# A change to a kernel

A Trainium2 kernel in raw Bass. Each change is traced through the code before it is run; then its result is given, and at the end why.

## The inputs

From the reference program:

~~~python
kernel_name = 'mk_metaformer_d1_conv_nchw1024_r4_504821'
~~~

The reference program's inputs, by name, type and shape:

~~~text
x: float32 [8, 256, 16, 16]
L0_conv_w1: float32 [8, 8]
L0_conv_b1: float32 [8]
L0_conv_gn_gamma: float32 [8]
L0_conv_gn_beta: float32 [8]
L0_conv_w_dw: float32 [8, 1, 3, 3]
L0_conv_b_dw: float32 [8]
L0_conv_w_pw: float32 [8, 8]
L0_conv_b_pw: float32 [8]
L0_conv_w_fp: float32 [8, 8]
L0_conv_b_fp: float32 [8]
L0_ffn_Wg: float32 [256, 8]
L0_ffn_W1: float32 [8, 256, 1024]
L0_ffn_b1: float32 [8, 1024]
L0_ffn_W2: float32 [8, 1024, 256]
L0_ffn_b2: float32 [8, 256]
~~~

## The kernel

This version passes the check below. Parts that the changes do not touch are left out, as marked.

~~~python
from contextlib import ExitStack
import numpy as np
import concourse.bass as bass
from concourse import mybir
ALU = mybir.AluOpType
ACT = mybir.ActivationFunctionType
AX_X = mybir.AxisListType.X
F32 = mybir.dt.float32
F16 = mybir.dt.float16
I32 = mybir.dt.int32
U32 = mybir.dt.uint32
U8 = mybir.dt.uint8
P = 128
B, C, H, W = 8, 256, 16, 16
PX = H * W
NTOK = B * PX
NBLK = NTOK // P
CG = 8
# ... lines 19 to 24 left out
TAPS = 3
E, F, TOP_K = 8, 1024, 2
DC, FC = C // P, F // P
SLOTS_MOST = NTOK * TOP_K
TILES = SLOTS_MOST // P + E - 1
TCOL = TILES + 1
TROWS = NTOK + P
EPS_C, EPS_G = 1e-6, 1e-5
XS, WS, HS, GS = 64.0, 256.0, 16.0, 16384.0
LOW = -3e38
PIECE = DC * F
EXPERT = 4 * PIECE
EARLY = 4
FIRST = SLOTS_MOST // P // E
QUARTERS = 4
NQ = E * QUARTERS
QF = F * DC // 2
NSTG = 4
QUARTERS_FIRST = QUARTERS
QUARTERS_AHEAD = QUARTERS + 1
# ... lines 45 to 51 stand in the diff
TINY = 1e-30
def _columns(widths):
    at, out = 0, {}
    for name, n in widths:
        out[name] = slice(at, at + n)
        at += n
    return out, at
CONST, NCONST = _columns([("ident", P), ("blocks", P), ("resize", H), ("own", CG),
                          ("tiles", TCOL), ("before", E * E), ("steps", NBLK), ("token", NBLK), ("rev", E),
                          ("spare", 1), ("minusrow", 1), ("spread", P), ("dft", DC * NMIX)])
C16, NC16 = _columns([("ident", P), ("earlier", P), ("ones", P), ("bias", P), ("iota", P), ("tiles", TCOL)])
PAR, NPAR = _columns([("w1", CG), ("wpw", CG), ("wdw", 9), ("b1", 1), ("gamma", 1), ("beta", 1),
                      ("bdw", 1), ("bpw", 1), ("bfp", 1), ("betarow", CG), ("wfp", CG * CG),
                      ("bpwrow", P), ("wg", HALVES * E), ("b1e", E * FC)])
def build(nc, x_tok, const, const16, params, w1, w2, b2, out):
    with ExitStack() as ctx:
        def sb(name, shape, dt=F32):
# ... lines 69 to 75 stand in the diff
        stg = late[:, 2 * (E - EARLY) * PIECE:].rearrange("p (s n) -> p s n", n=QF)
        xln_tok = late[:, 0:NBLK * C].rearrange("p (k c) -> p k c", c=C)
        o = NBLK * C
        xln_pad = late[:, o:o + NT * PAD * PAD].rearrange("p (t h w) -> p t h w", h=PAD, w=PAD)
        o += NT * PAD * PAD
        gated = late[:, o:o + NT * PX].rearrange("p (t n) -> p t n", n=PX)
# ... lines 82 to 88 stand in the diff
        xt = sb("xt", [P, NBLK, C])
        fb = sb("fb", [P, 6144])
        cst = sb("cst", [P, NCONST])
        c16 = sb("c16", [P, NC16], F16)
        par = sb("par", [P, NPAR])
        b2t = sb("b2t", [P, NBIAS, C])
        b1t = sb("b1t", [P, NBIAS, FC])
        perm = sb("perm", [P, E], U32)
        def view(at, n, dt=F32):
            v = fb[:, at:at + n]
            return v if dt is F32 else v.bitcast(dt)
        tapw = view(1024, TAPS * 96).rearrange("p (k m) -> p k m", m=96)
        coefw = view(1312, 4 * P).rearrange("p (t m) -> p t m", m=P)
        shifted = [view(at, 512) for at in (1824, 2336, 0, 512)]
        rf = view(2848, 2 * 512).rearrange("p (s n) -> p s n", s=2)
        xc = rf
        sq = view(3872, 2 * 2 * NF).rearrange("p (s n) -> p s n", s=2)
# ... lines 106 to 120 stand in the diff
        hlo = view(4608, F, F16).rearrange("p (s n) -> p s n", s=2)
        yb = view(5632, 2 * C).rearrange("p (s n) -> p s n", s=2)
        bn6 = sb("bn6", [P, NBLK, 6])
        mv = sb("mv", [P, NBLK, 2])
# ... lines 125 to 129 left out
        eps_c, eps_g = eps[:, 0:1], eps[:, 1:2]
        ones_row = sb("ones_row", [1, NT])
        w1d = view(5472, P)
        wpwd = sb("wpwd", [P, P])
        wfpd = view(5600, P)
# ... lines 135 to 142 left out
        r3 = view(5728, NT * 3).rearrange("p (t a) -> p t a", a=3)
        q3 = view(5776, NT * 6).rearrange("p (t a b) -> p t a b", a=3, b=2)
        s9 = late[:, o:o + NT * 9].rearrange("p (t a b) -> p t a b", a=3, b=3)
        dwm = sb("dwm", [P, NT])
        s2r = sb("s2r", [NT, 4, P])
        s2s = sb("s2s", [NT, 2, 16])
        s2c = sb("s2c", [P, NT])
        coef = sb("coef", [P, NT])
        bterm = sb("bterm", [P, NT])
# ... lines 152 to 159 stand in the diff
        sel16 = sb("sel16", [P, NBLK, E], F16)
# ... lines 161 to 172 stand in the diff
        gates = sb("gates", [P, TCOL])
# ... lines 174 to 180 stand in the diff
            return ps[:, 5 + s, :]
        const_in = sem("const_in")
        x_in = [sem(f"x_in{i}") for i in range(4)]
        stg_in = [sem(f"stg_in{i}") for i in range(NSTG)]
        bias_in = [sem(f"bias_in{i}") for i in range(NBIAS)]
        perm_done = sem("perm_done")
        spare_set = sem("spare_set")
        t_out = sem("t_out")
        xn_out = sem("xn_out")
        hi_done = sem("hi_done")
        x_logit_mm = sem("x_logit_mm")
        lo_done = sem("lo_done")
        dve_step = sem("dve_step")
        pad_zero = sem("pad_zero")
        ln_done = sem("ln_done")
        eps_set = sem("eps_set")
        var_c = sem("var_c")
        dev_c = sem("dev_c")
# ... lines 199 to 205 stand in the diff
        dft_done = sem("dft_done")
        sq_done = sem("sq_done")
        mag_done = sem("mag_done")
        root_done = sem("root_done")
# ... lines 210 to 224 left out
        map_done = sem("map_done")
        sig_done = sem("sig_done")
        z_done = sem("z_done")
        zt_done = sem("zt_done")
# ... lines 229 to 237 stand in the diff
        sel_done = sem("sel_done")
        prefix_mm = sem("prefix_mm")
        pay_done = sem("pay_done")
        hot_done = sem("hot_done")
        table_mm = sem("table_mm")
        table_done = sem("table_done")
        spare_zero = sem("spare_zero")
        g_in = [sem(f"g_in{i}") for i in range(UNROLL)]
        add_out = sem("add_out")
        xT_mm = sem("xT_mm")
        xT_done = sem("xT_done")
        l1_mm = sem("l1_mm")
# ... lines 250 to 255 left out
        def quarter(h, part):
            at, q = h // QUARTERS * EXPERT, h % QUARTERS
            if q < DC:
# ... lines 259 to 266 left out
        def staged(h):
            piece = stg[:, h % NSTG, :]
            return piece if h % QUARTERS < DC else piece.rearrange("p (f d) -> p f d", d=C)
        w1_dram = w1.rearrange("e (c p) f -> e p c f", p=P)
        w2_dram = w2.rearrange("e (c p) d -> e p c d", p=P)
        out_rows = out[0:NTOK, :].rearrange("(k p) c -> p k c", p=P)
        xn_dram = xn_rows[0:NTOK, :].rearrange("(k p) c -> p k c", p=P)
        x_dram = x_tok.rearrange("(k p) c -> p k c", p=P)
        col = lambda name, k=0: par[:, PAR[name].start + k:PAR[name].start + k + 1]
        cc = lambda name: cst[:, CONST[name]]
# ... lines 277 to 279 left out
        def _(sp):
            sp.dma_start(x_t := xt[:, 0:4, :], x_dram[:, 0:4, :]).then_inc(x_in[0], 16)
            sp.dma_start(par[:, :], params).then_inc(const_in, 16)
            sp.dma_start(cst[:, :], const).then_inc(const_in, 16)
            sp.dma_start(c16[:, :], const16).then_inc(const_in, 16)
            for q in range(1, 4):
# ... lines 286 to 292 stand in the diff
                    sp.reg_load(expert, perm[0:1, h // QUARTERS:h // QUARTERS + 1].bitcast(I32))
                e = sp.snap(expert, min_val=0, max_val=E - 1)
                if h >= NSTG:
                    sp.wait_ge(lo_done, h - NSTG + 1)
                q = h % QUARTERS
                if q < DC:
                    src = w1_dram[bass.ds(e, 1), :, q, :].rearrange("e p f -> (e p) f")
                else:
                    n = FC // 2
                    src = w2_dram[bass.ds(e, 1), :, (q - DC) * n:(q - DC + 1) * n, :].rearrange("e p c d -> (e p) c d")
                sp.dma_start(staged(h), src).then_inc(stg_in[h % NSTG], 16)
            tile_place, tile_expert = sp.alloc_register("tile_place"), sp.alloc_register("tile_expert")
            def biases(i):
                sp.reg_load(tile_place, texp[0:1, i:i + 1])
                at = sp.snap(tile_place, min_val=0, max_val=E - 1)
                sp.reg_load(tile_expert, perm[0:1, bass.ds(at, 1)].bitcast(I32))
                e = sp.snap(tile_expert, min_val=0, max_val=E - 1)
                if i >= NBIAS:
                    sp.wait_ge(y_done, i - NBIAS + 1)
                sp.dma_start(b1t[:, i % NBIAS, :], params[:, bass.ds(e * FC + PAR["b1e"].start, FC)])\
                    .then_inc(bias_in[i % NBIAS], 16)
# ... lines 314 to 332 stand in the diff
            for h in range(NSTG, quarters_at(0)[-1] + NSTG + 1):
                load(h)
            for n in range(1, TILES):
                if n + NBIAS - 1 < TILES:
                    biases(n + NBIAS - 1)
                for h in quarters_at(n):
                    if h + NSTG < NQ:
                        load(h + NSTG)
            sp.wait_ge(add_out, 16 * TILES)
        @block.gpsimd
# ... lines 343 to 363 stand in the diff
                    pool.wait_ge(padded, POOL_PADS)
                    pool.wait_ge(tr_copied, B)
                g.tensor_tensor(
                    out=gated[:, t].rearrange("p (h w) -> p h w", w=W), in0=xln_pad[:, t, 1:1 + H, 1:1 + W],
                    in1=sg[:, t, 0:H].unsqueeze(2).broadcast_to([P, H, W]), op=ALU.mult).then_inc(gate_row, 1)
            for t in range(DVE_GATES, NT):
                pool.wait_ge(gate_row, t + 1)
                gv = gated[:, t].rearrange("p (h w) -> p h w", w=W)
                g.tensor_tensor(out=gv, in0=gv, in1=sg[:, t, H:H + W].unsqueeze(1).broadcast_to([P, H, W]),
                                op=ALU.mult).then_inc(gate_col, 1)
            for u in range(NT // 2):
# ... lines 375 to 377 left out
                    pool.wait_ge(map_done, u - 1)
                for s in range(2):
                    t = 2 * u + s
                    g.tensor_tensor(
# ... lines 382 to 389 stand in the diff
            pool.wait_ge(xn_out, 16 * B)
            def gather(i):
                g = i % UNROLL
                if i >= UNROLL:
                    pool.wait_ge(xT_mm, i - (UNROLL - 1))
                nc.gpsimd.indirect_dma_start(
                    out=xg[:, g, :], out_offset=None, in_=xn_rows,
                    in_offset=bass.IndirectOffsetOnAxis(ap=idx[:, i:i + 1].bitcast(U32), axis=0),
                ).then_inc(g_in[g], 16)
            def add(i):
# ... lines 400 to 402 left out
                nc.gpsimd.indirect_dma_start(
                    out=out, out_offset=bass.IndirectOffsetOnAxis(ap=idx[:, i:i + 1].bitcast(U32), axis=0),
                    in_=yb[:, i % 2, :], in_offset=None, compute_op=ALU.add).then_inc(add_out, 16)
            for i in range(LEAD):
                gather(i)
            for i in range(TILES + LEAD):
# ... lines 409 to 413 left out
        def _(act):
            def split_hi(h):
                act.wait_ge(stg_in[h % NSTG], 16 * (h // NSTG + 1))
                nc.scalar.activation(quarter(h, 0), staged(h), ACT.Copy, scale=WS).then_inc(hi_done, 1)
            def deviation(dst, var, eps, done):
                nc.scalar.activation(dst, var, ACT.Sqrt, bias=eps[:, 0:1]).then_inc(done, 1)
# ... lines 420 to 425 left out
            for b in range(B):
# ... lines 427 to 435 left out
                nc.scalar.activation(xc[:, b % 2, :], ps[:, b % 2, :], ACT.Copy).then_inc(tr_copied, 1)
# ... lines 437 to 455 left out
            for g in range(2):
                n = NT // 2
                nc.scalar.activation(sg[:, g * n:(g + 1) * n, :],
                                     ps[:, 4, g * 256:(g + 1) * 256].rearrange("p (t n) -> p t n", t=n),
                                     ACT.Sigmoid, bias=col("b1"), scale=1.0 / H).then_inc(gate_sig, 1)
# ... lines 461 to 469 left out
            deviation(grs[:, :], gmv[:, :, 1], eps_g, dev_g)
            def sigmoids(u):
                act.wait_ge(map_done, u + 1)
                for t in (2 * u, 2 * u + 1):
                    if t == 0:
                        act.wait_ge(coef_done, 5)
                    if t >= 2:
# ... lines 477 to 513 stand in the diff
                if n >= 2:
                    act.wait_ge(h_done, n - 1)
                for f in range(FC):
                    a = nc.scalar.activation(hid[:, s, f * P:(f + 1) * P], h_ps(s)[:, f * P:(f + 1) * P],
                                             ACT.Gelu_apprx_tanh, bias=b1t[:, n % NBIAS, f:f + 1],
                                             scale=1.0 / (XS * WS))
                a.then_inc(gelu_done, 1)
        @block.tensor
        def _(pe):
            ident = cc("ident")
            dft = cc("dft").rearrange("p (c n) -> p c n", c=DC)
# ... lines 525 to 567 left out
            pe.wait_ge(tr_copied, B)
# ... lines 569 to 597 left out
            pe.transpose(ps[:, 5, 256:256 + NT], s2r[:, 2, :], ident[0:NT, 0:NT]).then_inc(small_mm, 1)
            taps(4)
            pe.wait_ge(small_ready, 5)
            pe.matmul(ps[:, 5, 288:288 + NT], cc("blocks"), bterm[:, :], start=True, stop=True).then_inc(small_mm, 1)
            taps(5)
            def back(b):
# ... lines 604 to 618 left out
                if b == B - 1:
# ... lines 620 to 626 left out
            for b in range(B - 2, B):
                back(b)
            pe.wait_ge(sel_done, 1)
            ones16, before16 = c16[:, C16["ones"]], c16[:, C16["earlier"]]
            selv = sel16[:, :, :].rearrange("p k e -> p (k e)")
            pre = ps[:, 5, 0:(NBLK + 1) * E].rearrange("p (k e) -> p k e", e=E)
            pe.matmul(pre[:, 0:NBLK, :], before16, sel16[:, :, :], start=True, stop=False, skip_group_check=True)
            for k in range(NBLK):
                n = NBLK - k
                m = pe.matmul(pre[:, k + 1:NBLK + 1, :], ones16,
# ... lines 637 to 657 stand in the diff
                pe.reg_load(expert[n % UNROLL], texp[0:1, n:n + 1])
            def piece(e, at, n):
                return wbytes[:, bass.ds(e * (2 * EXPERT) + 2 * at, 2 * n)].bitcast(F16)
            def step(n):
# ... lines 662 to 667 stand in the diff
                if two:
                    e2 = pe.snap(expert[(n - 2) % UNROLL], min_val=0, max_val=E - 1)
                if n < 2:
                    pe.wait_ge(xT_done, n + 1)
                else:
                    pe.wait_ge(h_done, n - 1)
                for f in range(FC):
                    for c in range(DC if one else 0):
                        pe.lower_ap(piece(e1, c * F + f * P + P - 1, 1))
                        pe.lower_ap(piece(e1, PIECE + c * F + f * P + P - 1, 1))
                    if two:
                        pe.lower_ap(piece(e2, 2 * PIECE + f * 2 * C, 2 * C))
                    for c in range(DC if one else 0):
# ... lines 681 to 683 left out
                        pe.matmul(dst, hi, xT[:, s, c * P:(c + 1) * P], start=(c == 0 and f % 4 == 0), stop=False,
                                  skip_group_check=True)
                        pe.matmul(dst, hi, xT[:, s, (2 + c) * P:(3 + c) * P], start=False, stop=False,
                                  skip_group_check=True)
                        m = pe.matmul(dst, lo, xT[:, s, c * P:(c + 1) * P], start=False, stop=(c == DC - 1),
                                      skip_group_check=True)
                        if (f, c) == (FC - 1, DC - 1):
                            m.then_inc(l1_mm, 1)
                    if two:
                        w = piece(e2, 2 * PIECE + f * 2 * C, 2 * C)
                        hi = piece(e2, 2 * PIECE + f * 2 * C, C)
                        pe.matmul(y_ps(s), hhi[:, s, f * P:(f + 1) * P], w, start=(f == 0), stop=False)
                        m = pe.matmul(y_ps(s)[:, 0:C], hlo[:, s, f * P:(f + 1) * P], hi, start=False,
# ... lines 697 to 699 left out
                    if f == 1 and n + 1 < TILES:
                        turn(n + 1)
                    if f == FC // 2 and n + 1 < TILES:
# ... lines 703 to 710 stand in the diff
            v = nc.vector
            steps = [0]
            def link(ins):
                steps[0] += 1
                ins.then_inc(dve_step, 1)
                dve.wait_ge(dve_step, steps[0])
            def split_lo(h):
                dve.wait_ge(hi_done, h + 1)
                v.scalar_tensor_tensor(out=quarter(h, 1), in0=staged(h), scalar=WS, in1=quarter(h, 0),
                                       op0=ALU.mult, op1=ALU.subtract).then_inc(lo_done, 1)
            def diag(dst, row):
                return v.tensor_tensor(out=dst.rearrange("p (g c) -> p g c", c=CG),
                                       in0=cc("blocks").rearrange("p (g c) -> p g c", c=CG),
                                       in1=row.unsqueeze(1).broadcast_to([P, P // CG, CG]), op=ALU.mult)
            v.memset(eps_c, EPS_C)
            v.memset(eps_g, EPS_G).then_inc(eps_set, 1)
            v.memset(ones_row[:, :], 1.0)
            v.memset(w1d[:, :], 1.0 / C).then_inc(small_ready, 1)
            def stats_c(b):
                if b % 2 == 0:
                    dve.wait_ge(x_in[b // 2], 16)
                for k in (2 * b, 2 * b + 1):
                    ins = v.bn_stats(bn6[:, k, :], xt[:, k, :])
                link(ins)
                for k in (2 * b, 2 * b + 1):
                    ins = v.bn_aggr(mv[:, k, :], bn6[:, k, :])
                ins.then_inc(var_c, 1)
            def norm_c(b):
                dve.wait_ge(dev_c, b + 1)
                link(v.reciprocal(rstd[:, 2 * b:2 * b + 2], dev[:, 2 * b:2 * b + 2]))
                for k in (2 * b, 2 * b + 1):
                    ins = v.tensor_scalar(xln_tok[:, k, :], xt[:, k, :], mv[:, k, 0:1], rstd[:, k:k + 1],
                                          ALU.subtract, ALU.mult)
                ins.then_inc(ln_done, 1)
            def power(t):
                dve.wait_ge(sq_done, t + 1)
                if t == 0:
                    dve.wait_ge(spare_set, 32)
                v.scalar_tensor_tensor(out=mag[:, t, :], in0=sq[:, t % 2, 0:NF], scalar=TINY, in1=sq[:, t % 2, NF:2 * NF],
                                       op0=ALU.max, op1=ALU.add).then_inc(mag_done, 1)
# ... lines 751 to 759 left out
            v.tensor_scalar(prow[:, CG:2 * CG], par[:, PAR["betarow"]], m1, None, ALU.subtract).then_inc(exp_in, 1)
# ... lines 761 to 765 left out
            link(v.tensor_tensor(out=prow[:, 4 * CG:5 * CG], in0=s1row, in1=cc("own"), op=ALU.mult))
            vcol, s1col = pcol[:, 3:4], pcol[:, 4:5]
            v.tensor_reduce(out=vcol, in_=prow[:, 3 * CG:4 * CG], axis=AX_X, op=ALU.add)
            link(v.tensor_reduce(out=s1col, in_=prow[:, 4 * CG:5 * CG], axis=AX_X, op=ALU.add))
            v.tensor_scalar(pcol[:, 5:14], par[:, PAR["wdw"]], vcol, None, ALU.mult)
            link(v.tensor_scalar(pcol[:, 14:15], vcol, col("bdw"), None, ALU.mult))
            v.scalar_tensor_tensor(out=pcol[:, 15:16], in0=s1col, scalar=col("bpw"), in1=pcol[:, 14:15],
                                   op0=ALU.mult, op1=ALU.add)
# ... lines 774 to 776 left out
            group = cc("blocks")[:, 0:P:CG]
            for k in range(TAPS * TAPS):
                ins = v.tensor_scalar(tapw[:, k % TAPS, k // TAPS * 32:k // TAPS * 32 + P // CG], group,
                                      pcol[:, 5 + k:6 + k], None, ALU.mult)
            ins.then_inc(tapw_done, 1)
            dve.wait_ge(small_mm, 1)
            for a in range(HALVES):
                v.tensor_tensor(out=wgc[:, a, :], in0=par[:, PAR["wg"].start + a * E:PAR["wg"].start + (a + 1) * E],
# ... lines 785 to 793 stand in the diff
            for b in range(2, B):
                if b + 1 < B:
                    stats_c(b + 1)
# ... lines 797 to 799 left out
            for b in (B - 2, B - 1):
# ... lines 801 to 803 left out
            v.tensor_tensor(out=xlg[:, :, :], in0=ps[:, 7, 0:NBLK * E].rearrange("p (k e) -> p k e", e=E),
                            in1=dev[:, :].unsqueeze(2).broadcast_to([P, NBLK, E]), op=ALU.mult)
            dve.wait_ge(padded, POOL_PADS)
            dve.wait_ge(tr_copied, B)
            link(v.tensor_reduce(out=tot[:, :], in_=rc[:, :, 0:H], axis=AX_X, op=ALU.add))
            v.tensor_copy(r3[:, :, 1:2], tot[:, :].unsqueeze(2))
            v.tensor_tensor(out=r3[:, :, 0:1], in0=tot[:, :].unsqueeze(2), in1=rc[:, :, H - 1:H], op=ALU.subtract)
            v.tensor_tensor(out=r3[:, :, 2:3], in0=tot[:, :].unsqueeze(2), in1=rc[:, :, 0:1], op=ALU.subtract)
            for n, c in ((0, W - 1), (1, 0)):
                v.tensor_copy(q3[:, :, 1, n:n + 1], rc[:, :, H + c:H + c + 1])
                for d, r in ((0, H - 1), (2, 0)):
                    ins = v.tensor_tensor(out=q3[:, :, d, n:n + 1], in0=rc[:, :, H + c:H + c + 1],
# ... lines 816 to 824 left out
            v.tensor_scalar(dwm[:, :], dwm[:, :], 1.0 / PX, col("bdw"), ALU.mult, ALU.add).then_inc(small_ready, 1)
# ... lines 826 to 835 left out
            v.tensor_tensor(out=row(0), in0=logits, in1=wide(0), op=ALU.subtract).then_inc(exp_in, 1)
# ... lines 837 to 852 left out
            for t in range(NT):
                ins = v.bn_aggr(gmv[:, t, :], gbn6[:, t, :])
            ins.then_inc(var_g, 1)
# ... lines 856 to 864 left out
            v.tensor_scalar(bterm[:, :], bterm[:, :], pcol[:, 15:16], None, ALU.add).then_inc(small_ready, 1)
            def weigh(t):
                if t >= 4:
                    dve.wait_ge(map_done, t // 2 - 1)
                v.tensor_scalar(coefw[:, t % 4, :], cc("blocks"), coef[:, t:t + 1], None, ALU.mult).then_inc(coef_done, 1)
# ... lines 870 to 873 left out
            v.tensor_reduce(out=fm[:, :, :], in_=mag.rearrange("p t (i j) -> p t i j", j=KW), axis=AX_X,
                            op=ALU.add).then_inc(fm_done, 1)
            dve.wait_ge(small_mm, 4)
            v.tensor_scalar(bias[:, :], ps[:, 5, 288:288 + NT], col("bfp"), None, ALU.add).then_inc(coef_done, 1)
# ... lines 878 to 881 left out
            def add_x(b):
                dve.wait_ge(zt_done, b + 1)
                v.tensor_tensor(out=xt[:, 2 * b:2 * b + 2, :], in0=ps[:, 2 + b % 2, :].rearrange("p (k c) -> p k c", c=C),
                                in1=xt[:, 2 * b:2 * b + 2, :], op=ALU.add).then_inc(t_done, 1)
            def stats_t(b):
                dve.wait_ge(t_done, b + 1)
                for k in (2 * b, 2 * b + 1):
                    ins = v.bn_stats(bn6[:, k, :], xt[:, k, :])
                link(ins)
# ... lines 891 to 903 stand in the diff
                    apply_gate(2 * b + 1)
                if b + 2 < B:
                    weigh(2 * b + 4)
                    weigh(2 * b + 5)
                if 2 <= b <= B:
# ... lines 909 to 911 left out
            link(v.tensor_tensor(out=lg[:, :, :], in0=ps[:, 4, 0:NBLK * E].rearrange("p (k e) -> p k e", e=E),
                                 in1=xlg[:, :, :], op=ALU.add))
            spread = lambda x: x.unsqueeze(2).broadcast_to([P, NBLK, E])
            rev = cc("rev").unsqueeze(1).broadcast_to([P, NBLK, E])
            source = lg
            for a in range(TOP_K):
                link(v.tensor_reduce(out=best[:, 0, :], in_=source[:, :, :], axis=AX_X, op=ALU.max))
                link(v.tensor_tensor(out=eq, in0=source[:, :, :], in1=spread(best[:, 0, :]), op=ALU.is_equal))
                link(v.tensor_tensor(out=eq, in0=eq, in1=rev, op=ALU.mult))
                link(v.tensor_reduce(out=best[:, 1, :], in_=eq, axis=AX_X, op=ALU.max))
                link(v.tensor_tensor(out=pick[:, a], in0=rev, in1=spread(best[:, 1, :]), op=ALU.is_equal))
                if a == 0:
                    source = rest
                    v.scalar_tensor_tensor(out=rest[:, :, :], in0=pick[:, 0], scalar=LOW, in1=lg[:, :, :],
                                           op0=ALU.mult, op1=ALU.add).then_inc(logit_done, 1)
                    dve.wait_ge(logit_done, 1)
# ... lines 928 to 934 stand in the diff
                                 in1=cc("steps").unsqueeze(1).broadcast_to([P, E, NBLK]), op=ALU.is_gt))
            link(v.tensor_reduce(out=tcnt[:, 0, :], in_=over, axis=AX_X, op=ALU.add))
            link(v.scalar_tensor_tensor(out=key, in0=tcnt[:, 0, :], scalar=float(E), in1=cc("rev"),
                                        op0=ALU.mult, op1=ALU.add))
            ahead = bn6[:, :, :].rearrange("p k a -> p (k a)")[:, 0:E * E].rearrange("p (e j) -> p e j", j=E)
            link(v.tensor_tensor(out=ahead, in0=key.unsqueeze(1).broadcast_to([P, E, E]),
                                 in1=key.unsqueeze(2).broadcast_to([P, E, E]), op=ALU.is_gt))
            low = view(2176 + E * NBLK, E * E).rearrange("p (e j) -> p e j", j=E)
            v.max(out=key_top, in_=key).then_inc(dve_step, 1)
            steps[0] += 1
            link(v.scalar_tensor_tensor(out=low, in0=ahead, scalar=float(P),
                                        in1=tcnt[:, 0, :].unsqueeze(1).broadcast_to([P, E, E]), op0=ALU.mult, op1=ALU.mult))
            v.max_index(out=perm[:, :], in_max=key_top, in_values=key).then_inc(perm_done, 1)
# ... lines 948 to 987 stand in the diff
            link(v.tensor_scalar(place16[:, 2], psum_pick[:, 1], GS, None, ALU.mult))
# ... lines 989 to 1002 stand in the diff
                if n >= 2:
                    dve.wait_ge(l2_mm, n - 1)
                v.tensor_scalar(hhi[:, s, :], hid[:, s, :], HS, None, ALU.mult).then_inc(hhi_done, 1)
                dve.wait_ge(hhi_done, n + 1)
                v.scalar_tensor_tensor(out=hlo[:, s, :], in0=hid[:, s, :], scalar=HS, in1=hhi[:, s, :],
                                       op0=ALU.mult, op1=ALU.subtract).then_inc(h_done, 1)
            def scaled(n):
# ... lines 1010 to 1013 left out
                    dve.wait_ge(add_out, 16 * n - 16)
                v.scalar_tensor_tensor(out=yb[:, s, :], in0=b2t[:, n % NBIAS, :], scalar=WS * HS, in1=y_ps(s)[:, C:2 * C],
                                       op0=ALU.mult, op1=ALU.add).then_inc(ylo_done, 1)
# ... lines 1017 to 1033 stand in the diff
                    scaled(n - 2)
def _constants():
    p = np.arange(P)
    c = np.zeros((P, NCONST), np.float32)
    c[:, CONST["ident"]] = np.eye(P)
# ... lines 1039 to 1042 left out
    np.add.at(resize, (lo, np.arange(H)), 1 - (pos - lo))
    np.add.at(resize, (np.minimum(lo + 1, CG - 1), np.arange(H)), pos - lo)
    c[:, CONST["resize"]] = resize[p % CG] / KW
    c[:, CONST["own"]] = p[:, None] % CG == np.arange(CG)
    c[:, CONST["tiles"]] = np.arange(TCOL)
    c[:, CONST["before"]] = (np.arange(E)[None, :] < np.arange(E)[:, None]).ravel()
    c[:, CONST["steps"]] = P * np.arange(NBLK)
    c[:, CONST["token"]] = P * np.arange(NBLK)[None, :] + p[:, None] - NTOK
    c[:, CONST["rev"]] = E - np.arange(E)
    c[:, CONST["minusrow"]] = -p[:, None]
    c[:, CONST["spare"]] = NTOK + p[:, None]
# ... lines 1054 to 1069 left out
    h[:, C16["tiles"]] = np.arange(TCOL)
# ... lines 1071 to 1104 left out
~~~

## The check

Each version is built for the chip and then run in the instruction-level simulator with its race detector on. The run must end, and the outputs must be finite and agree with the reference within bounds. A version can fail by a data race, a semaphore race, a deadlock, NaN or inf, wrong values, a read of memory that it has not written, or a refusal by the build. The simulator fills memory that was never written with NaN and refuses most reads of bytes that still belong to an earlier tile. The race detector takes semaphore waits and drains, with what follows from them, as order. Queue order serves between TensorE's matmuls and transposes, except in the row-tile case below; on another engine it does not order a compute instruction's write after an earlier compute instruction's read, whatever the distance. It also counts as data races, when nothing orders them, two engines on one PSUM bank and 32-partition quadrant, reads included; two matmuls from different row tiles of one tiling mode into one bank and quadrant; and two Pool instructions in which different Q7 cores both read or both write the same 16 partitions, the cores being counted from each operand's start partition. A wait on an engine's compute instruction covers its earlier compute instructions. Most reads of SBUF or PSUM bytes last written under another tensor's name are refused, padding included.

## Change 1, to the kernel above

~~~diff
--- before.py
+++ after.py
@@ -45,7 +45,7 @@
 UNROLL = 4
 LEAD = 3
 NBIAS = 4
-LATE_ROWS = B - 2
+SCALES_BEHIND = 5
 MULTIPLES = 1.5 * P * 2 ** 23
 DVE_GATES = 12
 POOL_PADS = 6
@@ -69,7 +69,7 @@
             return ctx.enter_context(nc.sbuf_tensor(name, shape, dt))
         def sem(name):
             return ctx.enter_context(nc.semaphore(name))
-        xn_rows = nc.dram_tensor("xn_rows", [TROWS, 2 * C], F16, kind="Internal").ap()
+        xn_rows = nc.dram_tensor("xn_rows", [TROWS, C], F32, kind="Internal").ap()
         wbytes = sb("wt", [P, 2 * (E * EXPERT + NSTG * 2 * QF)], U8)
         wt = wbytes[:, :].bitcast(F16)
         late = wt[:, EARLY * EXPERT:].bitcast(F32)
@@ -82,7 +82,7 @@
         z = gated
         o += NT * PX
         mag = late[:, o:o + NT * NF].rearrange("p (t n) -> p t n", n=NF)
-        zrow = late[:, o:o + C].bitcast(F16)
+        zrow = late[:, o:o + C]
         o += NT * NF
         sg = late[:, o:o + NT * (H + W)].rearrange("p (t n) -> p t n", n=H + W)
         o += NT * (H + W)
@@ -106,15 +106,12 @@
         sig = view(4448, 2 * PX).rearrange("p (s n) -> p s n", s=2)
         def place(n, at, size):
             return wt[:, n * EXPERT + at:n * EXPERT + at + size]
-        hot = place(1, 0, 2 * NBLK * P).rearrange("p (a r k) -> p a r k", a=TOP_K, k=NBLK)
-        by_row = place(1, 2 * NBLK * P, NBLK * P).rearrange("p (r k) -> p r k", k=NBLK)
-        by_tile = place(1, 3 * NBLK * P, 2 * NBLK * TCOL).rearrange("p (i q) -> p i q", q=2 * NBLK)
+        hot = place(1, 0, 2 * NBLK * P).rearrange("p (q r) -> p q r", r=P)
         xn = place(2, 0, EXPERT).bitcast(F32).rearrange("p (k n) -> p k n", n=C)
-        xrow = place(3, 0, EXPERT).rearrange("p (k n) -> p k n", n=2 * C)
         eq = view(1152, NBLK * E).rearrange("p (k e) -> p k e", e=E)
         rest = view(1280, NBLK * E).rearrange("p (k e) -> p k e", e=E)
-        pay = view(2400, 2 * NBLK * 4 * TCOL // 2, F16).rearrange("p (v i q) -> p v i q", v=4, i=TCOL)
-        xg = view(0, UNROLL * C, F16).rearrange("p (s n) -> p s n", s=UNROLL)
+        pay = late[:, 0:2560].bitcast(F16).rearrange("p (q v i) -> p q v i", v=4, i=TCOL)
+        xg = view(0, UNROLL * C).rearrange("p (s n) -> p s n", s=UNROLL)
         xT = view(1024, 512, F16).rearrange("p (s n) -> p s n", s=2)
         hid = view(1536, 2 * F).rearrange("p (s n) -> p s n", s=2)
         hhi = view(3584, F, F16).rearrange("p (s n) -> p s n", s=2)
@@ -152,8 +149,8 @@
         bias = sb("bias", [P, NT])
         fm = sb("fm", [P, NT, H])
         tmv = sb("tmv", [P, NBLK, 2])
-        trs = sb("trs", [P, NBLK])
         trs64 = sb("trs64", [P, NBLK])
+        minus_half = sb("minus_half", [P, NBLK])
         lg = sb("lg", [P, NBLK, E])
         best = sb("best", [P, 2, NBLK])
         sgl = sb("sgl", [P, NBLK, E])
@@ -161,12 +158,12 @@
         cnt = sb("cnt", [P, E])
         tcnt = sb("tcnt", [P, 3, E])
         slot = sb("slot", [P, NBLK, E])
-        pick = view(1664, 2 * NBLK * E).rearrange("p (a k e) -> p a k e", a=2, k=NBLK)
+        pick, picked = [late[:, at:at + 2 * NBLK * E].rearrange("p (a k e) -> p a k e", a=2, k=NBLK) for at in (2880, 3136)]
         psum_pick = sb("picked", [P, 2, 2, NBLK])
         shift64 = sb("shift64", [P, NBLK])
         place16 = sb("place16", [P, 4, 2, NBLK], F16)
-        tok16 = sb("tok16", [P, 2, NBLK], F16)
-        texpf = view(1920, TCOL * E).rearrange("p (i e) -> p i e", e=E)
+        tok16 = sb("tok16", [P, NBLK], F16)
+        texpf = late[:, 2560:2560 + TCOL * E].rearrange("p (i e) -> p i e", e=E)
         texpc = sb("texpc", [P, TCOL])
         texp = sb("texp", [P, TCOL], I32)
         idx = sb("idx", [P, TCOL], I32)
@@ -174,7 +171,7 @@
         found = sb("found", [P, TCOL])
         ps = ctx.enter_context(nc.psum_tensor("ps", [P, 8, 512], F32))
         QB, WB = [6, 7], [0, 1]
-        xT_ps = ps[:, 0, 0:256].bitcast(F16)
+        xT_ps = ps[:, 0, 0:256]
         def h_ps(s):
             return ps[:, 1 + 2 * s:3 + 2 * s, :].rearrange("p b n -> p (b n)")
         def y_ps(s):
@@ -199,7 +196,6 @@
         var_g = sem("var_g")
         dev_g = sem("dev_g")
         var_t = sem("var_t")
-        dev_t = sem("dev_t")
         tr_done = sem("tr_done")
         tr_copied = sem("tr_copied")
         padded = sem("padded")
@@ -229,9 +225,8 @@
         t_done = sem("t_done")
         xn_done = sem("xn_done")
         trs_done = sem("trs_done")
-        tables_set = sem("tables_set")
-        xhi_done = sem("xhi_done")
-        xlo_done = sem("xlo_done")
+        pool_step = sem("pool_step")
+        xThi_done = sem("xThi_done")
         logit_mm = sem("logit_mm")
         logit_done = sem("logit_done")
         sigl_done = sem("sigl_done")
@@ -286,7 +281,7 @@
                 sp.dma_start(xt[:, 4 * q:4 * q + 4, :], x_dram[:, 4 * q:4 * q + 4, :]).then_inc(x_in[q], 16)
             sp.wait_ge(spare_zero, 1)
             sp.dma_start(xn_rows[NTOK:TROWS, :], zrow).then_inc(spare_set, 16)
-            sp.dma_start(out[NTOK:TROWS, :], zrow.bitcast(F32)).then_inc(spare_set, 16)
+            sp.dma_start(out[NTOK:TROWS, :], zrow).then_inc(spare_set, 16)
             place, expert = sp.alloc_register("place"), sp.alloc_register("expert")
             def load(h):
                 if h % QUARTERS == 0:
@@ -314,19 +309,18 @@
                 sp.dma_start(b2t[:, i % NBIAS, :], b2[0:1, bass.ds(e * C, C)].broadcast_to([P, C]))\
                     .then_inc(bias_in[i % NBIAS], 16)
             def rows_out(b):
-                sp.wait_ge(xhi_done, 2 * b + 2)
-                sp.wait_ge(xlo_done, 2 * b + 2)
-                sp.dma_start(xn_dram[:, 2 * b:2 * b + 2, :], xrow[:, 2 * b:2 * b + 2, :]).then_inc(xn_out, 16)
+                sp.wait_ge(xn_done, 2 * b + 2)
+                sp.dma_start(xn_dram[:, 2 * b:2 * b + 2, :], xn[:, 2 * b:2 * b + 2, :]).then_inc(xn_out, 16)
             for b in range(B):
                 sp.wait_ge(t_done, b + 1)
                 sp.dma_start(out_rows[:, 2 * b:2 * b + 2, :], xt[:, 2 * b:2 * b + 2, :]).then_inc(t_out, 16)
-            for b in range(B - NSTG + 1):
-                rows_out(b)
+                if b == B - 2:
+                    for early in range(B - 1):
+                        rows_out(early)
             sp.wait_ge(perm_done, 1)
             for h in range(NSTG):
                 load(h)
-                if h + 1 < NSTG:
-                    rows_out(B - NSTG + 1 + h)
+            rows_out(B - 1)
             sp.wait_ge(table_done, 2)
             for i in range(NBIAS):
                 biases(i)
@@ -343,21 +337,25 @@
         def _(pool):
             nc.gpsimd.memset(late[:, NBLK * C:NBLK * C + NT * PAD * PAD], 0.0).then_inc(pad_zero, 1)
             nc.gpsimd.memset(zrow, 0.0).then_inc(spare_zero, 1)
+            nc.gpsimd.memset(minus_half[:, :], -0.5)
             nc.gpsimd.memset(fb[:, 1824:2848], 0.0)
             nc.gpsimd.memset(fb[:, 0:1024], 0.0).then_inc(pad_zero, 1)
             g = nc.gpsimd
             pool.wait_ge(pad_zero, 2)
-            def rows_lo(b):
-                for k in (2 * b, 2 * b + 1):
-                    pool.wait_ge(xhi_done, k + 1)
-                    g.tensor_tensor(out=xrow[:, k, C:2 * C], in0=xn[:, k, :], in1=xrow[:, k, 0:C],
-                                    op=ALU.subtract).then_inc(xlo_done, 1)
+            def scales(b):
+                at = slice(2 * b, 2 * b + 2)
+                pool.wait_ge(var_t, b + 1)
+                g.tensor_scalar(trs64[:, at], tmv[:, at, 1], EPS_G, 1.0 / XS ** 2, ALU.add, ALU.mult).then_inc(pool_step, 1)
+                pool.wait_ge(pool_step, 2 * b + 1)
+                g.tensor_tensor(out=trs64[:, at], in0=trs64[:, at], in1=minus_half[:, at], op=ALU.pow)\
+                    .then_inc(pool_step, 1)
+                pool.wait_ge(pool_step, 2 * b + 2)
+                g.scalar_tensor_tensor(out=shift64[:, at], in0=tmv[:, at, 0], scalar=-1.0, in1=trs64[:, at],
+                                       op0=ALU.mult, op1=ALU.mult).then_inc(trs_done, 1)
             for b in range(POOL_PADS):
                 pool.wait_ge(tr_copied, b + 1)
                 g.tensor_copy(inner(2 * b, 2), xc[:, b % 2, :].rearrange("p (t h w) -> p t h w", t=2, w=W))\
                     .then_inc(padded, 1)
-            g.tensor_scalar(by_row, c16[:, C16["iota"]].unsqueeze(2).broadcast_to([P, P, NBLK]), -1.0, 0.0,
-                            ALU.mult, ALU.add).then_inc(tables_set, 1)
             for t in range(NT):
                 pool.wait_ge(gate_sig, t // CG + 1)
                 if t == 0:
@@ -382,8 +380,10 @@
                         out=rf[:, u % 2, s * PX:(s + 1) * PX].rearrange("p (i j) -> p i j", j=W),
                         in0=cc("resize").unsqueeze(2).broadcast_to([P, H, W]),
                         in1=fm[:, t, :].unsqueeze(1).broadcast_to([P, H, W]), op=ALU.mult).then_inc(rf_done, 1)
-            for b in range(B):
-                rows_lo(b)
+                if u >= SCALES_BEHIND:
+                    scales(u - SCALES_BEHIND)
+            for b in range(B - SCALES_BEHIND, B):
+                scales(b)
             pool.wait_ge(table_done, 1)
             pool.wait_ge(spare_set, 32)
             pool.wait_ge(t_out, 16 * B)
@@ -477,37 +477,37 @@
                         act.wait_ge(z_done, t - 1)
                     nc.scalar.activation(sig[:, t % 2, :], ps[:, WB[u % 2], (t % 2) * PX:(t % 2 + 1) * PX],
                                          ACT.Sigmoid, bias=bias[:, t:t + 1]).then_inc(sig_done, 1)
-            def rows_hi(b):
-                act.wait_ge(trs_done, 1 if b < LATE_ROWS else 2)
+            def rows(b):
+                act.wait_ge(trs_done, b + 1)
                 for k in (2 * b, 2 * b + 1):
                     nc.scalar.activation(xn[:, k, :], xt[:, k, :], ACT.Identity, bias=shift64[:, k:k + 1],
                                          scale=trs64[:, k:k + 1]).then_inc(xn_done, 1)
-                for k in (2 * b, 2 * b + 1):
-                    act.wait_ge(xn_done, k + 1)
-                    nc.scalar.activation(xrow[:, k, 0:C], xn[:, k, :], ACT.Copy).then_inc(xhi_done, 1)
-            def deviations(b, n):
-                act.wait_ge(var_t, b + n)
-                deviation(trs[:, 2 * b:2 * (b + n)], tmv[:, 2 * b:2 * (b + n), 1], eps_g, dev_t)
+            def turned_hi(n):
+                act.wait_ge(xT_mm, n + 1)
+                if n >= 2:
+                    act.wait_ge(l1_mm, n - 1)
+                nc.scalar.activation(xT[:, n % 2, 0:C], xT_ps, ACT.Copy).then_inc(xThi_done, 1)
             for u in range(B):
                 sigmoids(u)
                 if u in (0, 1, 4, 5):
                     shift(u + 4 if u < 2 else u + 2)
-            deviations(0, LATE_ROWS)
-            for b in range(LATE_ROWS - 1):
-                rows_hi(b)
-            deviations(LATE_ROWS, B - LATE_ROWS)
-            for b in range(LATE_ROWS - 1, B):
-                rows_hi(b)
-            act.wait_ge(logit_done, 2)
-            nc.scalar.activation(sgl[:, :, :], lg[:, :, :], ACT.Sigmoid).then_inc(sigl_done, 1)
+                if u > SCALES_BEHIND:
+                    rows(u - SCALES_BEHIND - 1)
+            for b in range(B - SCALES_BEHIND - 1, B):
+                rows(b)
             for h in range(QUARTERS_FIRST):
                 split_hi(h)
+            act.wait_ge(logit_done, 2)
+            nc.scalar.activation(sgl[:, :, :], lg[:, :, :], ACT.Sigmoid, scale=1.0 / XS).then_inc(sigl_done, 1)
             nc.scalar.activation(scrap[:, :], eps_c, ACT.Gelu_apprx_tanh)
+            turned_hi(0)
             for n in range(TILES):
                 s = n % 2
-                if n == 0:
-                    act.wait_ge(table_mm, 2)
+                if n + 1 < TILES:
+                    turned_hi(n + 1)
                 for h in quarters_at(n):
+                    if h == QUARTERS:
+                        act.wait_ge(table_mm, 2)
                     split_hi(h)
                 act.wait_ge(bias_in[n % NBIAS], 32 * (n // NBIAS + 1))
                 act.wait_ge(l1_mm, n + 1)
@@ -637,21 +637,20 @@
                               sel16[:, k:k + 1, :].broadcast_to([P, n, E]), start=False, stop=(k == NBLK - 1),
                               skip_group_check=True)
             m.then_inc(prefix_mm, 1)
-            def table(v, bank):
+            def table(v, n, bank):
                 for k in range(2 * NBLK):
                     if k % NBLK == 0:
-                        pe.wait_ge(hot_done, k // NBLK + 1 if v == 0 else 3)
-                    m = pe.matmul(ps[:, bank, 0:2 * TCOL], hot[:, k // NBLK, :, k % NBLK], pay[:, v:v + 2, :, k],
+                        pe.wait_ge(hot_done, k // NBLK + 1 if v == 1 else 3)
+                    m = pe.matmul(ps[:, bank, 0:n * TCOL], hot[:, k, :], pay[:, k, v:v + n, :].rearrange("p v i -> p (v i)"),
                                   start=(k == 0), stop=(k == 2 * NBLK - 1))
                 m.then_inc(table_mm, 1)
-            table(0, 7)
+            table(1, 1, 7)
             pe.wait_ge(table_done, 2)
-            ident16 = c16[:, C16["ident"]]
             def turn(n):
                 g = n % UNROLL
                 pe.wait_ge(g_in[g], 16 * (n // UNROLL) + 16)
-                for c in range(4):
-                    m = pe.transpose(xT_ps[:, c * P:(c + 1) * P], xg[:, g, c * P:(c + 1) * P], ident16)
+                for c in range(DC):
+                    m = pe.transpose(xT_ps[:, c * P:(c + 1) * P], xg[:, g, c * P:(c + 1) * P], ident)
                 m.then_inc(xT_mm, 1)
             expert = [pe.alloc_register(f"expert{n}") for n in range(UNROLL)]
             def load_expert(n):
@@ -662,6 +661,8 @@
                 s = n % 2
                 one, two = n < TILES, n >= 2
                 if n % FIRST == 0 and n < FIRST * E:
+                    pe.wait_ge(lo_done, QUARTERS * (n // FIRST) + DC)
+                if n % FIRST == 2 and n < FIRST * E:
                     pe.wait_ge(lo_done, QUARTERS * (n // FIRST + 1))
                 if one:
                     e1 = pe.snap(expert[n % UNROLL], min_val=0, max_val=E - 1)
@@ -703,8 +704,9 @@
                         load_expert(n + 1)
             turn(0)
             load_expert(0)
-            table(2, 6)
             for n in range(TILES + 2):
+                if n == 2:
+                    table(2, 2, 6)
                 step(n)
         @block.vector
         def _(dve):
@@ -785,9 +787,7 @@
                                 in1=ps[:, 5, 0:E], op=ALU.subtract)
             diag(w1d[:, :], par[:, PAR["w1"]]).then_inc(small_ready, 1)
             diag(wpwd[:, :], par[:, PAR["wpw"]])
-            v.tensor_copy(tok16[:, :, :], cc("token").unsqueeze(1).broadcast_to([P, TOP_K, NBLK]))
-            v.tensor_scalar(by_tile, c16[:, C16["tiles"]].unsqueeze(2).broadcast_to([P, TCOL, 2 * NBLK]), float(P), None,
-                            ALU.mult)
+            v.tensor_copy(tok16[:, :], cc("token"))
             link(v.tensor_reduce(out=prow[:, 5 * CG:6 * CG], in_=par[:, PAR["wfp"]].rearrange("p (o c) -> p o c", c=CG),
                                  axis=AX_X, op=ALU.add))
             diag(wfpd[:, :], prow[:, 5 * CG:6 * CG])
@@ -891,13 +891,6 @@
                 for k in (2 * b, 2 * b + 1):
                     ins = v.bn_aggr(tmv[:, k, :], bn6[:, k, :])
                 ins.then_inc(var_t, 1)
-            def invert(b, n):
-                dve.wait_ge(dev_t, 1 if b == 0 else 2)
-                at = slice(2 * b, 2 * (b + n))
-                link(v.reciprocal(trs[:, at], trs[:, at]))
-                link(v.tensor_scalar(trs64[:, at], trs[:, at], XS, None, ALU.mult))
-                v.scalar_tensor_tensor(out=shift64[:, at], in0=tmv[:, at, 0], scalar=-1.0, in1=trs64[:, at],
-                                       op0=ALU.mult, op1=ALU.mult).then_inc(trs_done, 1)
             for b in range(B + 2):
                 if b < B:
                     apply_gate(2 * b)
@@ -928,7 +921,6 @@
             v.tensor_tensor(out=sel16[:, :, :], in0=pick[:, 0], in1=pick[:, 1], op=ALU.add).then_inc(sel_done, 1)
             add_x(B - 1)
             stats_t(B - 1)
-            invert(0, LATE_ROWS)
             dve.wait_ge(prefix_mm, 1)
             over = view(2176, E * NBLK).rearrange("p (e k) -> p e k", k=NBLK)
             link(v.tensor_tensor(out=over, in0=ps[:, 5, NBLK * E:(NBLK + 1) * E].unsqueeze(2).broadcast_to([P, E, NBLK]),
@@ -948,40 +940,52 @@
             link(v.tensor_reduce(out=tcnt[:, 1, :], in_=low, axis=AX_X, op=ALU.add))
             link(v.tensor_tensor(out=slot[:, :, :], in0=ps[:, 5, 0:NBLK * E].rearrange("p (k e) -> p k e", e=E),
                                  in1=tcnt[:, 1, :].unsqueeze(1).broadcast_to([P, NBLK, E]), op=ALU.add))
-            picked = view(1152, 2 * NBLK * E).rearrange("p (a k e) -> p a k e", a=2, k=NBLK)
             def choose(dst, src):
                 link(v.tensor_tensor(out=picked, in0=pick, in1=src.unsqueeze(1).broadcast_to([P, TOP_K, NBLK, E]),
                                      op=ALU.mult))
                 link(v.tensor_reduce(out=dst, in_=picked, axis=AX_X, op=ALU.add))
             choose(psum_pick[:, 0], slot[:, :, :])
-            link(v.tensor_scalar(found[:, 0:2 * NBLK].rearrange("p (a k) -> p a k", a=TOP_K), psum_pick[:, 0],
-                                 -(P - 1) / 2, MULTIPLES, ALU.add, ALU.add))
             near = found[:, 0:2 * NBLK].rearrange("p (a k) -> p a k", a=TOP_K)
-            v.tensor_scalar(place16[:, 1], near, MULTIPLES, None, ALU.subtract)
-            link(v.scalar_tensor_tensor(out=place16[:, 0], in0=near, scalar=MULTIPLES, in1=psum_pick[:, 0],
+            minus_row = gates[:, 0:2 * NBLK].rearrange("p (a k) -> p a k", a=TOP_K)
+            link(v.tensor_scalar(near, psum_pick[:, 0], -(P - 1) / 2, MULTIPLES, ALU.add, ALU.add))
+            v.tensor_scalar(place16[:, 1], near, MULTIPLES, 1.0 / P, ALU.subtract, ALU.mult)
+            link(v.scalar_tensor_tensor(out=minus_row, in0=near, scalar=MULTIPLES, in1=psum_pick[:, 0],
                                         op0=ALU.subtract, op1=ALU.subtract))
+            iota16, tiles16 = c16[:, C16["iota"]], c16[:, C16["tiles"]]
+            over_tiles = lambda x, n: x.unsqueeze(2).broadcast_to([P, n, TCOL])
             flat = lambda x: x.rearrange("p a k -> p (a k)")
-            over_tiles = lambda x: flat(x).unsqueeze(1).broadcast_to([P, TCOL, 2 * NBLK])
-            dve.wait_ge(tables_set, 1)
-            link(v.tensor_tensor(out=pay[:, 0], in0=by_tile, in1=over_tiles(place16[:, 1]), op=ALU.is_equal))
-            v.tensor_tensor(out=pay[:, 1], in0=pay[:, 0], in1=over_tiles(tok16[:, :, :]), op=ALU.mult)
+            link(v.tensor_scalar(place16[:, 0], minus_row, -1.0, None, ALU.mult))
+            v.tensor_tensor(out=pay[:, :, 0, :], in0=tiles16.unsqueeze(1).broadcast_to([P, 2 * NBLK, TCOL]),
+                            in1=over_tiles(flat(place16[:, 1]), 2 * NBLK), op=ALU.is_equal).then_inc(pay_done, 1)
             for a in range(TOP_K):
-                v.tensor_tensor(out=hot[:, a], in0=by_row, in1=place16[:, 0, a].unsqueeze(1).broadcast_to([P, P, NBLK]),
-                                op=ALU.is_equal).then_inc(hot_done, 1)
-            invert(LATE_ROWS, B - LATE_ROWS)
-            dve.wait_ge(table_mm, 1)
-            link(v.tensor_scalar(found[:, :], ps[:, 7, TCOL:2 * TCOL], cc("spare"), None, ALU.add))
-            v.scalar_tensor_tensor(out=idx[:, :], in0=ps[:, 7, 0:TCOL], scalar=cc("minusrow"), in1=found[:, :],
-                                   op0=ALU.mult, op1=ALU.add).then_inc(table_done, 1)
+                half = slice(a * NBLK, (a + 1) * NBLK)
+                v.tensor_tensor(out=hot[:, half, :], in0=iota16.unsqueeze(1).broadcast_to([P, NBLK, P]),
+                                in1=place16[:, 0, a].unsqueeze(2).broadcast_to([P, NBLK, P]), op=ALU.is_equal)
+                dve.wait_ge(pay_done, 1)
+                v.tensor_tensor(out=pay[:, half, 1, :], in0=pay[:, half, 0, :], in1=over_tiles(tok16[:, :], NBLK),
+                                op=ALU.mult).then_inc(hot_done, 1)
             link(v.scalar_tensor_tensor(out=tcnt[:, 2, :], in0=tcnt[:, 1, :], scalar=1.0 / P, in1=tcnt[:, 0, :],
                                         op0=ALU.mult, op1=ALU.add))
+            dve.wait_ge(trs_done, B)
+            v.tensor_tensor(out=lg[:, :, :], in0=lg[:, :, :], in1=trs64[:, :].unsqueeze(2).broadcast_to([P, NBLK, E]),
+                            op=ALU.mult).then_inc(logit_done, 1)
+            dve.wait_ge(table_mm, 1)
+            link(v.scalar_tensor_tensor(out=found[:, :], in0=ps[:, 7, 0:TCOL], scalar=0.0,
+                                        in1=cc("minusrow").broadcast_to([P, TCOL]), op0=ALU.is_lt, op1=ALU.mult))
+            v.scalar_tensor_tensor(out=idx[:, :], in0=ps[:, 7, 0:TCOL], scalar=cc("spare"), in1=found[:, :],
+                                   op0=ALU.add, op1=ALU.add).then_inc(table_done, 1)
             link(v.tensor_tensor(out=texpf[:, :, :], in0=cc("tiles").unsqueeze(2).broadcast_to([P, TCOL, E]),
                                  in1=tcnt[:, 2, :].unsqueeze(1).broadcast_to([P, TCOL, E]), op=ALU.is_ge))
             link(v.tensor_reduce(out=texpc[:, :], in_=texpf[:, :, :], axis=AX_X, op=ALU.add))
             v.tensor_scalar(texp[:, :], texpc[:, :], float(E - 1), None, ALU.min).then_inc(table_done, 1)
-            v.tensor_tensor(out=lg[:, :, :], in0=lg[:, :, :], in1=trs[:, :].unsqueeze(2).broadcast_to([P, NBLK, E]),
-                            op=ALU.mult).then_inc(logit_done, 1)
-            for h in range(QUARTERS_FIRST):
+            def rows_T(n):
+                dve.wait_ge(xThi_done, n + 1)
+                at = xT[:, n % 2, :]
+                v.tensor_tensor(out=at[:, C:2 * C], in0=xT_ps, in1=at[:, 0:C], op=ALU.subtract).then_inc(xT_done, 1)
+            for h in range(DC):
+                split_lo(h)
+            rows_T(0)
+            for h in range(DC, QUARTERS_FIRST):
                 split_lo(h)
             dve.wait_ge(sigl_done, 1)
             choose(psum_pick[:, 1], sgl[:, :, :])
@@ -989,14 +993,9 @@
             link(v.scalar_tensor_tensor(out=place16[:, 3], in0=psum_pick[:, 1], scalar=GS, in1=place16[:, 2],
                                         op0=ALU.mult, op1=ALU.subtract))
             for n in (2, 3):
-                ins = v.tensor_tensor(out=pay[:, n], in0=pay[:, 0], in1=over_tiles(place16[:, n]), op=ALU.mult)
+                ins = v.tensor_tensor(out=pay[:, :, n, :], in0=pay[:, :, 0, :], in1=over_tiles(flat(place16[:, n]), 2 * NBLK),
+                                      op=ALU.mult)
             ins.then_inc(hot_done, 1)
-            def rows_T(n):
-                s = n % 2
-                dve.wait_ge(xT_mm, n + 1)
-                if n >= 2:
-                    dve.wait_ge(l1_mm, n - 1)
-                v.tensor_copy(xT[:, s, :], xT_ps).then_inc(xT_done, 1)
             def halves(n):
                 s = n % 2
                 dve.wait_ge(gelu_done, n + 1)
@@ -1017,17 +1016,17 @@
                 dve.wait_ge(ylo_done, n + 1)
                 v.tensor_tensor_reduce(out=yb[:, s, :], in0=y_ps(s)[:, 0:C], in1=yb[:, s, :], scale=gates[:, n:n + 1],
                                        scalar=0.0, op0=ALU.add, op1=ALU.add, accum_out=s2c[:, 0:1]).then_inc(y_done, 1)
-            rows_T(0)
-            dve.wait_ge(table_mm, 2)
-            unscale = 1.0 / (GS * WS * HS)
-            link(v.tensor_scalar(gates[:, :], ps[:, 6, 0:TCOL], unscale, None, ALU.mult))
-            link(v.scalar_tensor_tensor(out=gates[:, :], in0=ps[:, 6, TCOL:2 * TCOL], scalar=unscale, in1=gates[:, :],
-                                        op0=ALU.mult, op1=ALU.add))
             for n in range(TILES + 2):
+                if n == 2:
+                    dve.wait_ge(table_mm, 2)
+                    unscale = 1.0 / (GS * WS * HS)
+                    link(v.tensor_scalar(gates[:, :], ps[:, 6, 0:TCOL], unscale, None, ALU.mult))
+                    link(v.scalar_tensor_tensor(out=gates[:, :], in0=ps[:, 6, TCOL:2 * TCOL], scalar=unscale,
+                                                in1=gates[:, :], op0=ALU.mult, op1=ALU.add))
+                if 1 <= n <= TILES:
+                    halves(n - 1)
                 if n + 1 < TILES:
                     rows_T(n + 1)
-                if 1 <= n <= TILES:
-                    halves(n - 1)
                 for h in quarters_at(n):
                     split_lo(h)
                 if n >= 2:
~~~

### Trace

1. Hunks in order.
- SCALES_BEHIND replaces LATE_ROWS.
- `xn_rows` becomes [TROWS, C] F32, and `zrow` becomes F32.
- `hot`, `pay`, `xg`, `pick`, `picked`, `texpf` and `tok16` are re-laid. `by_row`, `by_tile`, `xrow` and `trs` go, and `minus_half` comes.
- `xT_ps` becomes F32 in bank 0.
- Semaphores `dev_t`, `tables_set`, `xhi_done` and `xlo_done` go. `pool_step` and `xThi_done` come.
- SP stores `xn` directly.
- Pool computes `trs64` and `shift64` in `scales`.
- ACT gets `rows` and `turned_hi`, and the `table_mm` wait moves to h == QUARTERS.
- PE: `table` takes n, `turn` makes two F32 transposes, the `lo_done` waits are split, and the second table moves to n == 2.
- DVE: `invert` goes, payload and index arithmetic change, `rows_T` subtracts, the gates move to n == 2, and `halves(n - 1)` now precedes `rows_T(n + 1)`.

2. Shapes. TILES = 4096/128 + 7 = 39, TCOL = 40, FIRST = 4. `pay` holds 32·4·40 = 5120 halfwords = 2560 words. `texpf` takes 320 words to 2880, `pick` runs to 3136 and `picked` to 3392. All lie inside the 4096 words of `xln_tok`. `xg` is 4·256 = 1024 words, the same bytes as before. `xT_ps` is 256 F32 columns, one KiB of bank 0. The pieces fit.

3. Can expert weights overwrite `pay` or `hot` before the second table? `late` starts at expert place 4, so h ≥ 16 writes it, and `hot` sits in place 1, h = 4 to 7. ACT waits `table_mm` 2 before `split_hi(4)`, and `split_lo(h)` waits `hi_done`. Both overlays are protected by `if h == QUARTERS: act.wait_ge(table_mm, 2)`.

4. Does that wait make a cycle? Table two is issued after step 1. Step 1 needs `xT_done` 2. That comes from `rows_T(1)` in DVE trip 0, which needs `xThi_done` 2 from `turned_hi(1)`. On ACT, `turned_hi(1)` comes before the quarters of trip 0, and on DVE `rows_T(1)` comes before `split_lo`. Step 0 needs `lo_done` 2 and `xT_done` 1, both from before the loop. The third `hot_done` is also from before the loop. No cycle appears.

5. Bank 6. Table two writes it before step 2. DVE reads it into `gates` at trip 2, before `halves(1)`. `y_ps(1)` is bank 6, written first in step 3 behind `h_done` 2, and `halves(1)` gives that after the reads. The bank is ordered.

6. Pool `scales(b)`. Each stage waits for the last: `pool_step` 2b+1, then 2b+2. `minus_half` is written before the `pad_zero` increments that Pool waits for. `shift64` and `trs64` reach ACT through `trs_done` b+1, and `trs64` reaches DVE through `dve.wait_ge(trs_done, B)`. The Trainium skill does not say whether Pool takes pow; the verdict does not lean on it.

7. Index arithmetic. A filled slot holds token − NTOK < 0, so `found` = −p, and idx = token − NTOK + NTOK + p − p = token. An empty slot gives NTOK + p, a spare row. The logits keep their scale: `trs64` is XS·rstd and the sigmoid divides by XS. The values agree.

8. Who writes xT, and who waits for it? `turned_hi(n)` on ACT writes `xT[:, n % 2, 0:C]`. `rows_T(n)` on DVE writes the upper half and increments `xT_done`. PE's step reads both halves. Its waits are `if n < 2: pe.wait_ge(xT_done, n + 1)` and `else: pe.wait_ge(h_done, n - 1)`. From n = 2 on, the read rests on `h_done` alone.

9. What did `h_done` n−1 cover in the old order? Trip n−1 on DVE ran `rows_T(n)`, then `halves(n - 2)`, which raised `h_done` to n−1. So `h_done` n−1 covered `rows_T(n)` as an earlier DVE instruction. In the new order trip n−1 runs `halves(n - 2)` first and `rows_T(n)` after it.

10. By hand for n = 2. ACT trip 0 does `turned_hi(1)` and gelu(0), giving `gelu_done` 1. DVE trip 1 runs `halves(0)`, giving `h_done` 1. Only then does `rows_T(2)` wait `xThi_done` 3 and write xT slot 0. `turned_hi(2)` belongs to ACT trip 1, after gelu(0), so `h_done` 1 does not cover it either. PE step 2 waits `h_done` 1, and its first matmul reads `xT[:, 0, 0:P]`.

11. Does another PE wait close this? At n = 2, `lo_done` ≥ 4 is met by splits 0 to 3 before the loop. Table two waits `hot_done` 3, also before the loop. `turn(2)` in step 1 waits only `g_in`. At n = 4, `lo_done` ≥ 6 names h = 5, and the body of `quarters_at` is left out, but n = 2 needs no such line. Lines 681 to 683 are left out too: three lines, where the three names `hi`, `lo` and `dst` must be defined before use. No printed wait orders the read.

12. Middle trip n = 10. Step 10 waits `h_done` 9, raised by `halves(8)` in DVE trip 9. `rows_T(10)` follows in that trip. The same gap is open. At the last, n = 38, `h_done` 37 comes from `halves(36)`, with `rows_T(38)` behind it.

13. The PSUM side has the same gap. `turn(n + 1)` at f == 1 of step n rewrites `xT_ps` in bank 0. The readers of tile n's contents are `turned_hi(n)` on ACT and `rows_T(n)` on DVE. At n = 2, `turn(3)` is behind `g_in` and `h_done` 1 only, so TensorE may write bank 0 while ACT or DVE reads it. The Trainium skill's PSUM page calls two engines on one bank and quadrant a collision. For n = 0 and 1, `xT_done` n+1 does order `turn(n + 1)` after both readers.

14. Writing xT over old readers: `turned_hi(n)` waits `l1_mm` n−1, which covers the matmuls of tile n−2 on that slot, and `rows_T` follows through `xThi_done`. Only the write-to-read direction is open.

15. Weighing. Layouts, table placement, bank 6 and the Pool scales hold. The swap of `halves` and `rows_T` removes the implied order on which PE's `h_done` wait depended. From step 2 on, the xT reads have no order against the ACT and DVE writes, and bank 0 has no order between `turn(3)` and its readers. A race detector working from waits should meet this on any schedule; wrong values would be only a consequence. The forecast is a data race, first at tile 2.

Verdict before the run: it fails with a data race (chance of passing: 4 in 100).

### Result

The version was refused by the build.

~~~text
ValueError: I-1366: Engine Pool is invalid for TensorScalarPtr instruction. Must be DVE. A scalar_tensor_tensor runs only on the Vector engine (DVE), and the compiler refuses the program. Use nc.vector.scalar_tensor_tensor
  line 1100, in kernel: build(nc, *aps, out)
  line 336, in build: @block.gpsimd
  line 384, in _: scales(u - SCALES_BEHIND)
  line 353, in scales: g.scalar_tensor_tensor(out=shift64[:, at], in0=tmv[:, at, 0], scalar=-1.0, in1=trs64[:, at],
~~~

## Trying a fix

The message refuses `g.scalar_tensor_tensor` in `scales`: that instruction runs only on DVE, and `g` is `nc.gpsimd`. The change moved the `shift64` product there from `invert`. Step 6 followed its order but not its engine. A repair that keeps the product on Pool must form -mean times `trs64` from instructions Pool takes. A `tensor_scalar` can put -mean into `shift64` first, and a `tensor_tensor` can multiply after the existing wait for `pool_step` 2b+2; no count changes. No other printed Pool line uses that form.

Steps 8 to 13 hold as well: `h_done` n-1 comes from `halves(n - 2)`, ahead of `rows_T(n)`. PE must wait `xT_done` n+1 for every tile. Waiting on PE keeps the new DVE order, and orders `turn(n + 1)` after both readers of bank 0.

~~~diff
--- before.py
+++ after.py
@@ -346,4 +346,5 @@
                 at = slice(2 * b, 2 * b + 2)
                 pool.wait_ge(var_t, b + 1)
+                g.tensor_scalar(shift64[:, at], tmv[:, at, 0], -1.0, 0.0, ALU.mult, ALU.add)
                 g.tensor_scalar(trs64[:, at], tmv[:, at, 1], EPS_G, 1.0 / XS ** 2, ALU.add, ALU.mult).then_inc(pool_step, 1)
                 pool.wait_ge(pool_step, 2 * b + 1)
@@ -351,6 +352,6 @@
                     .then_inc(pool_step, 1)
                 pool.wait_ge(pool_step, 2 * b + 2)
-                g.scalar_tensor_tensor(out=shift64[:, at], in0=tmv[:, at, 0], scalar=-1.0, in1=trs64[:, at],
-                                       op0=ALU.mult, op1=ALU.mult).then_inc(trs_done, 1)
+                g.tensor_tensor(out=shift64[:, at], in0=shift64[:, at], in1=trs64[:, at], op=ALU.mult)\
+                    .then_inc(trs_done, 1)
             for b in range(POOL_PADS):
                 pool.wait_ge(tr_copied, b + 1)
@@ -669,7 +670,7 @@
                 if two:
                     e2 = pe.snap(expert[(n - 2) % UNROLL], min_val=0, max_val=E - 1)
-                if n < 2:
+                if one:
                     pe.wait_ge(xT_done, n + 1)
-                else:
+                if two:
                     pe.wait_ge(h_done, n - 1)
                 for f in range(FC):
~~~

The wait for `pool_step` 2b+2 covers both factors, and `trs_done` still rises once per b. The `xT_done` wait makes no cycle: `rows_T(n)` needs `turned_hi(n)`, which needs `turn(n)` from step n-1 and the `l1_mm` of step n-2. Steps 39 and 40 skip it, so the count ends at 39. The main risk is a later refusal of `pow` on Pool, though the build got past tracing that line; left-out lines may hide another fault. Passing is more likely than not. Chance of passing: 72 in 100.

The patched version passed the check.

The run confirms that Pool takes the split form and that the patched version passes; it was not run on a chip. The patch cures both faults and keeps the new DVE order. The `xT_done` wait was not tested alone, so its need is not proven by a run. "PE must wait `xT_done` n+1" is too strong: `rows_T(n + 1)` before `halves(n - 1)` would also restore the cover.

## Why change 1 failed

The rule that decides the case is the build's: a Pool queue may issue only the instruction forms that Pool has, whatever the operands and waits. Before the change `invert` issued this product through `v`, which protected it.

A second rule decides the patch's hunk in PE's step, although no run showed that fault: a wait on an engine's compute instruction covers its earlier compute instructions and none of its later ones. The old DVE order put `rows_T(n)` ahead of the increment that PE waited for.

On a chip. The build refuses this version, so no program exists and nothing reaches a chip.

The trace in hindsight. Step 6 went wrong. It walked the three stages of `scales` and checked their waits, but asked about engine legality only for pow. The last stage was assumed to be as free of its engine as tensor_scalar and tensor_tensor. The passing build answers the pow question: Pool takes it in the form written. Step 6 also places the `minus_half` memset before both `pad_zero` increments; it stands after the first and before the second, and `pool.wait_ge(pad_zero, 2)` still covers it.

The printed code gave a hint, not a proof. Every other printed scalar_tensor_tensor is issued through `v`, and the diff moves this one from `v` to `g`.

Step 15 ranked the race first with no build check weighed against it. The reasoning of steps 8 to 11 and 13 holds against the code for tile 2, but the failing version never reached the race detector, so that race was not run. Step 12 claims more than the printed code shows for n = 10. It passes over the `lo_done` wait under `n % FIRST == 2`, which there asks for 12. If `split_lo(11)` stands in DVE trip 9, after `rows_T(10)`, that wait would order the read, and the body of `quarters_at` that decides this is left out. At n = 38 that wait does not apply, since 38 is not below `FIRST * E`, so the gap there stands. The sentence before the patch that steps 8 to 13 hold is too wide in the same way. The patched version has the added order.

To carry over. When a change moves work from the Vector engine to Pool, check each moved instruction form against what Pool may issue, scalar_tensor_tensor included, before tracing its semaphores. A refusal by the build comes ahead of any race.
